# Transformer layer with self-attention, cross-attention, MLP and a closing cross-attention

A Trainium2 kernel in raw Bass, and a series of changes to it. Each change is traced through the code, then its result is given.

The kernel runs projection, attention, MLP and closing phases over four sequences, with one instruction stream per engine and semaphores as the only order between engines. In `attention_phase` each sequence has 64 score tiles of 128 by 512: `pe` forms a score in PSUM, the vector engine applies the mask into the eight-slot ring `tile` and adds `away`, the scalar engine takes the exponential, and `pe` transposes the result for the product with `v`. Tiles form four groups of 16. At the end of a group, `rowsum` is inverted, spread, transposed into `scale_bank` and multiplied into the context. The tail of a sequence, with its last group and four output tiles, runs in `late` between the steps of the next sequence.

## The inputs

The reference program's inputs, by name, type and shape:

~~~text
x: float32 [4, 512, 512]
ctx_2048: float32 [4, 512, 512]
mask_1x1xSxS2_fc1: float32 [1, 1, 512, 512]
mask_Bx1xSxS2_ff1: float32 [4, 1, 512, 512]
L0_xattn_ln1_s: float32 [512]
L0_xattn_ln1_b: float32 [512]
L0_xattn_w_qkv: float32 [512, 1536]
L0_xattn_b_qkv: float32 [1536]
L0_xattn_w_ao: float32 [512, 512]
L0_xattn_b_ao: float32 [512]
L0_xattn_ln2_s: float32 [512]
L0_xattn_ln2_b: float32 [512]
L0_xattn_w_q: float32 [512, 512]
L0_xattn_b_q: float32 [512]
L0_xattn_w_kv: float32 [512, 1024]
L0_xattn_b_kv: float32 [1024]
L0_xattn_w_co: float32 [512, 512]
L0_xattn_b_co: float32 [512]
L0_xattn_ln3_s: float32 [512]
L0_xattn_ln3_b: float32 [512]
L0_xattn_w1: float32 [512, 2048]
L0_xattn_b1: float32 [2048]
L0_xattn_w2: float32 [2048, 512]
L0_xattn_b2: float32 [512]
L1_xattn_w_q: float32 [512, 512]
L1_xattn_w_k: float32 [512, 512]
L1_xattn_w_v: float32 [512, 512]
L1_xattn_w_o: float32 [512, 512]
L1_xattn_alpha: float32 []
~~~

## The kernel

This version passes the check below. Parts that the changes do not touch are left out, as marked.

~~~python
from contextlib import ExitStack
import concourse.bass as bass
from concourse import mybir
F32 = mybir.dt.float32
F32R = mybir.dt.float32r
ALU = mybir.AluOpType
ACT = mybir.ActivationFunctionType
P = 128
B, S, H = 4, 512, 512
NH, HD = 16, 32
T = S // P
C = H // P
FF = 4 * H
M = FF // P
GH = P // HD
G = NH // GH
TILES = NH * T
EPS = 1e-5
HI, LO = 0, 1
PASSES = ((HI, HI), (LO, HI), (HI, LO))
def wait(eng, sem, value):
    if not isinstance(value, int) or value > 0:
        eng.wait_ge(sem, value)
def hold(dve, sem, value, cell):
    wait(dve, sem, value)
    dve.memset(cell, 0.0)
def over_batch(eng, step):
    step(0)
    with eng.Fori(1, B) as b:
        step(b)
class Place:
    def __init__(self, nc, ctx, phase):
        self.nc, self.ctx, self.phase, self.sems = nc, ctx, phase, []
    def sb(self, name, shape, dt=F32):
        return self.ctx.enter_context(self.nc.sbuf_tensor(f"{self.phase}_{name}", shape, dt))
    def sem(self, name):
        self.sems.append(self.ctx.enter_context(self.nc.semaphore(f"{self.phase}_{name}")))
        return self.sems[-1]
    def clear_sems(self):
        with self.nc.Block() as block:
            @block.sync
            def _(sp):
                for s in self.sems:
                    sp.sem_clear(s)
def chunks(w):
    return w.rearrange("(c p) n -> p c n", p=P)
def tiles(x, b):
    return x[b, :, :].rearrange("(t p) n -> p t n", p=P)
def row(v, n):
    return v.rearrange("(a n) -> a n", a=1).broadcast_to([P, n])
def project_phase(nc, name, ps, ident, x, norm, transposed, natural, scratch):
    blocks = [w for w, _, _ in transposed] + [w for w, _ in natural]
    nb, nt = len(blocks), len(transposed)
    outs = nb * G
    with ExitStack() as ctx, ExitStack() as work:
# ... lines 56 to 93 left out
        def _(sp):
            loads = [(staged[:, i], chunks(blocks[i])) for i in range(nb)]
            loads += [(bcol[:, i, :], bias) for i, (_, bias, _) in enumerate(transposed)]
            loads += [(brow[:], row(bias, H)) for _, bias in natural]
            if norm:
                loads += [(ln_s[:], norm[0]), (ln_b[:], norm[1])]
            sp.dma_start(xt[:], tiles(x, 0)).then_inc(x_in, 16)
            for to, src in loads:
                sp.dma_start(to, src).then_inc(w_in, 16)
            def step(b):
                if not isinstance(b, int):
                    if norm:
                        wait(sp, normed, b * T)
                    else:
                        wait(sp, turned, b * C)
                    sp.dma_start(xt[:], tiles(x, b)).then_inc(x_in, 16)
                for n in range(outs):
                    wait(sp, ready, b * outs + n + 1)
                    blk, g = divmod(n, G)
                    if blk < nt:
                        to = scratch["heads"][transposed[blk][2], b, g, :, :, :]
                        sp.dma_start(to.rearrange("k p n -> p k n"), out[:, n % 4].bitcast(F32))\
                          .then_inc(stored[n % 4], 16)
                    else:
                        sp.dma_start(scratch["v"][b, :, g, :], out[:, n % 4, 0, :].bitcast(F32))\
                          .then_inc(stored[n % 4], 16)
            over_batch(sp, step)
            for s in stored:
                sp.wait_ge(s, 16 * B * outs // 4)
        @block.scalar
        def _(act):
            n_in = 16 * (nb + nt + len(natural) + (2 if norm else 0))
            act.wait_ge(w_in, n_in)
            for i in range(nb):
                act.activation(w[:, i, HI], staged[:, i], ACT.Copy).then_inc(w_hi, 1)
            act.wait_ge(eps_set, 1)
            def step(b):
                if norm:
                    act.wait_ge(stat, b * (2 * T + 1) + 2 * T)
                    act.activation(std[:], mv[:, :, 1], ACT.Sqrt, bias=eps[:, 0:1]).then_inc(std_done, 1)
                for c in range(C):
                    n = b * C + c
                    wait(act, cut, n - 1)
                    act.wait_ge(turned, n + 1)
                    if norm:
                        act.activation(full[:, c % 2], turn_bank(c), ACT.Identity, bias=ln_b[:, c:c + 1],
                                       scale=ln_s[:, c:c + 1]).then_inc(full_done, 1)
                    else:
                        act.activation(full[:, c % 2], turn_bank(c), ACT.Copy).then_inc(full_done, 1)
                for n in range(nt * G):
                    blk, g = divmod(n, G)
                    use = b * (outs // 4) + n // 4
                    wait(act, stored[n % 4], 16 * use)
                    act.wait_ge(made, b * outs + n + 1)
                    act.activation(out[:, n % 4, HI], made_bank(n), ACT.Identity, bias=bcol[:, blk, g:g + 1])\
                       .then_inc(rounded, 1)
            over_batch(act, step)
        @block.vector
        def _(dve):
            dve.memset(eps[:], EPS).then_inc(eps_set, 1)
            dve.wait_ge(w_in, 16 * (nb + nt + len(natural) + (2 if norm else 0)))
            for i in range(nb):
                dve.wait_ge(w_hi, i + 1)
                dve.tensor_tensor(w[:, i, LO], staged[:, i], w[:, i, HI].bitcast(F32), ALU.subtract)\
                   .then_inc(w_lo, 1)
            def step(b):
                dve.wait_ge(x_in, 16 * b + 16)
                if norm:
                    done = b * (2 * T + 1)
                    for t in range(T):
                        dve.bn_stats(stats[:, t, :], xt[:, t, :]).then_inc(stat, 1)
                    hold(dve, stat, done + T, held[:, 0:1])
                    for t in range(T):
                        dve.bn_aggr(mv[:, t, :], stats[:, t, :]).then_inc(stat, 1)
                    dve.wait_ge(std_done, b + 1)
                    dve.reciprocal(rstd[:], std[:]).then_inc(stat, 1)
                    dve.wait_ge(stat, done + 2 * T + 1)
                    wait(dve, turned, b * C)
                    for t in range(T):
# ... lines 173 to 197 left out
        def _(pe):
            def step(b):
                for c in range(C):
                    n = b * C + c
                    wait(pe, full_done, n - 1)
                    if c == 0:
                        if norm:
                            pe.wait_ge(normed, b * T + T)
                        else:
                            pe.wait_ge(x_in, 16 * b + 16)
                    for t in range(T):
                        mm = pe.transpose(turn_bank(c)[:, t * P:(t + 1) * P], xh[:, t, c * P:(c + 1) * P], ident[:])
                    mm.then_inc(turned, 1)
                pe.wait_ge(cut, b * C + C)
                pe.wait_ge(w_lo, nb)
                for n in range(outs):
                    blk, g = divmod(n, G)
                    wait(pe, ready, b * outs + n - 3)
                    k = 0
                    for c in range(C):
                        for a, m in PASSES:
                            part = slice(g * P, (g + 1) * P)
                            if blk < nt:
                                lhsT, rhs = w[:, blk, a, c, part], xT[:, m, c, :]
                            else:
                                lhsT, rhs = xT[:, a, c, part], w[:, blk, m, c, :]
                            mm = pe.matmul(made_bank(n), lhsT, rhs, start=(k == 0), stop=(k == 3 * C - 1))
                            k += 1
                    mm.then_inc(made, 1)
            over_batch(pe, step)
        work.close()
        pl.clear_sems()
def attention_phase(nc, name, ps, ident, scratch, q_slot, k_slot, mask, w_o, b_o, x, x_out):
    per_seq_mask = mask.shape[0] == B
    SLOTS = 8
    RING = 8
    ADD_LAG = 2
    LAG = 4
    TAKE_LAG = LAG - 1
    with ExitStack() as ctx, ExitStack() as work:
        pl = Place(nc, ctx, name)
        qs = pl.sb("qs", [3 * HD, SLOTS, S], F32R)
        ks = pl.sb("ks", [3 * HD, SLOTS, S], F32R)
        v = pl.sb("v", [P, T, H])
        msk = pl.sb("msk", [P, T, S])
        away = pl.sb("away", [P, T, S])
# ... lines 244 to 252 left out
        cn = pl.sb("cn", [P, S])
        cT = pl.sb("cT", [P, 2, G, S], F32R)
        w = pl.sb("w", [P, 2, C, H], F32R)
        xt = pl.sb("xt", [P, T, H])
        brow = pl.sb("brow", [P, H])
        xo = pl.sb("xo", [P, 2, H])
        staged = pT[:, 0, :, 0, :]
        w_in, w_hi, w_lo = pl.sem("w_in"), pl.sem("w_hi"), pl.sem("w_lo")
        head_in = [pl.sem(f"head_in{i}") for i in range(SLOTS)]
        v_in, mask_in, x_in = pl.sem("v_in"), pl.sem("mask_in"), pl.sem("x_in")
        away_done = pl.sem("away_done")
        scores = pl.sem("scores")
        masked = pl.sem("masked")
        added = pl.sem("added")
        probs = pl.sem("probs")
        turned = pl.sem("turned")
        taken = pl.sem("taken")
        ones_set = pl.sem("ones_set")
        inv_done = pl.sem("inv_done")
        spread_done = pl.sem("spread_done")
        scale_turned = pl.sem("scale_turned")
        scale_done = pl.sem("scale_done")
        ctx_made = pl.sem("ctx_made")
        ctx_done = pl.sem("ctx_done")
        ctx_hi, ctx_lo = pl.sem("ctx_hi"), pl.sem("ctx_lo")
        with_bias = pl.sem("with_bias")
        out_made = pl.sem("out_made")
        out_ready = pl.sem("out_ready")
        stored = [pl.sem(f"stored{i}") for i in range(2)]
        score_bank = lambda i: ps[:, i % 2, :]
        turn_bank = lambda i: ps[:, 2 + i % 2, :]
        out_bank = lambda i: ps[:, 4 + i % 2, :]
        ctx_bank = ps[:, 6, :]
        scale_bank = ps[:, 7, :]
        block = work.enter_context(nc.Block())
        def over_sequences(eng, step, late):
            step(0, None)
            with eng.Fori(1, B) as b:
                step(b, b - 1)
            for i in range(TILES):
                late(B - 1, i)
        PV_AT = LAG + 3
        @block.sync
        def _(sp):
            sp.dma_start(staged, chunks(w_o)).then_inc(w_in, 16)
            sp.dma_start(brow[:], row(b_o, H)).then_inc(w_in, 16)
            if not per_seq_mask:
                sp.dma_start(msk[:], tiles(mask[:, 0], 0)).then_inc(mask_in, 16)
            def store(b):
                for t in range(T):
                    wait(sp, out_ready, b * T + t + 1)
                    sp.dma_start(x_out[b, t * P:(t + 1) * P, :], xo[:, t % 2, :]).then_inc(stored[t % 2], 16)
            def late(b, i):
                if i == 32:
                    store(b)
            def step(b, before):
                if per_seq_mask:
                    wait(sp, masked, b * TILES)
                    wait(sp, away_done, b)
                    sp.dma_start(msk[:], tiles(mask[:, 0], b)).then_inc(mask_in, 16)
                for h in range(NH):
                    g, j = divmod(h, GH)
                    s, mine = h % SLOTS, slice(j * HD, (j + 1) * HD)
                    wait(sp, scores, b * TILES + (h - SLOTS + 1) * T)
                    q, k = (scratch["heads"][n, b, g, :, mine, :] for n in (q_slot, k_slot))
                    sp.dma_start(qs[0:2 * HD, s].bitcast(F32), q)\
                      .then_inc(head_in[s], 16)
                    sp.dma_start(qs[2 * HD:3 * HD, s].bitcast(F32), q[HI]).then_inc(head_in[s], 16)
                    sp.dma_start(ks[0:HD, s].bitcast(F32), k[HI]).then_inc(head_in[s], 16)
                    sp.dma_start(ks[HD:3 * HD, s].bitcast(F32), k).then_inc(head_in[s], 16)
                    if h == 4:
                        wait(sp, ctx_made, b * G)
                        sp.dma_start(v[:], scratch["v"][b, :, :, :]).then_inc(v_in, 16)
                    if before is not None and h == 8:
                        late(before, 32)
                    if h == 9:
                        wait(sp, out_ready, b * T)
                        sp.dma_start(xt[:], tiles(x, b)).then_inc(x_in, 16)
            over_sequences(sp, step, late)
            for s in stored:
                sp.wait_ge(s, 16 * B * T // 2)
        @block.gpsimd
        def _(pool):
            def spread_group(b, g):
                wait(pool, inv_done, b * G + g + 1)
                wait(pool, scale_turned, b * G + g)
                for t in range(T):
                    pool.tensor_tensor(spread[:, t], inv[:, :, t:t + 1].broadcast_to([P, GH, HD]), ones[:],
                                       ALU.mult).then_inc(spread_done, 1)
            def rest_of_group(b, g):
                wait(pool, ctx_hi, b * G + g + 1)
                pool.tensor_tensor(cT[:, LO, g], cn[:], cT[:, HI, g].bitcast(F32), ALU.subtract).then_inc(ctx_lo, 1)
            def late(b, i):
                if i == 4:
                    spread_group(b, G - 1)
                if i == 8:
                    rest_of_group(b, G - 1)
            def step(b, before):
                if before is not None:
                    late(before, 4)
                    late(before, 8)
                for g in range(G - 1):
                    spread_group(b, g)
                    rest_of_group(b, g)
                wait(pool, x_in, 16 * b + 16)
                for t in range(T):
                    pool.tensor_tensor(xt[:, t, :], xt[:, t, :], brow[:], ALU.add).then_inc(with_bias, 1)
            pool.memset(ones[:], 1.0).then_inc(ones_set, 1)
            pool.wait_ge(ones_set, 1)
            pool.wait_ge(w_in, 32)
            over_sequences(pool, step, late)
        @block.scalar
        def _(act):
            def end_group(b, g, i):
                if i == 8:
                    wait(act, scale_turned, b * G + g + 1)
                    wait(act, ctx_done, b * G + g)
                    act.activation(scale[:], scale_bank, ACT.Copy).then_inc(scale_done, 1)
                if i == 11:
                    wait(act, ctx_done, b * G + g + 1)
                    if g == 0:
                        wait(act, out_made, b * T)
                    act.activation(cT[:, HI, g], cn[:], ACT.Copy).then_inc(ctx_hi, 1)
            def take(b, n):
                h, t = divmod(n, T)
                g, j = divmod(h, GH)
                if n % (GH * T) == 0:
                    wait(act, ctx_made, b * G + g - 1)
                act.wait_ge(turned, b * TILES + n + 1)
                act.activation(pT[:, g % 2, j, :, t * P:(t + 1) * P],
                               turn_bank(n).rearrange("p (k q) -> p k q", k=T), ACT.Copy).then_inc(taken, 1)
            def late(b, i):
                if i < TAKE_LAG:
                    take(b, TILES - TAKE_LAG + i)
                if i < GH * T:
                    end_group(b, G - 1, i)
            def step(b, before):
                for i in range(TILES):
                    h, t = divmod(i, T)
                    g, j = divmod(h, GH)
                    if t == 0 and j == 0:
                        wait(act, inv_done, b * G + g - 1)
                    act.wait_ge(added, b * TILES + i + 1)
                    act.activation(tile[:, i % RING], tile[:, i % RING], ACT.Exp, scale=-1.0,
                                   bias=least[:, i % RING:i % RING + 1],
                                   accum_out=rowsum[:, g % 2, j, t:t + 1]).then_inc(probs, 1)
                    if before is not None:
                        late(before, i)
                    if i >= TAKE_LAG:
                        take(b, i - TAKE_LAG)
                    if g > 0:
                        end_group(b, g - 1, i % (GH * T))
            act.wait_ge(w_in, 32)
            act.activation(w[:, HI], staged, ACT.Copy).then_inc(w_hi, 1)
            act.wait_ge(w_lo, 1)
            over_sequences(act, step, late)
        @block.vector
        def _(dve):
            def add(b, n):
                t = n % T
                dve.tensor_tensor_reduce(out=tile[:, n % RING], in0=tile[:, n % RING], in1=away[:, t, :],
                                         scale=1.0, scalar=3.0e38, op0=ALU.add, op1=ALU.min,
                                         accum_out=least[:, n % RING:n % RING + 1]).then_inc(added, 1)
            def end_group(b, g, i):
                if i == 4:
                    wait(dve, probs, b * TILES + (g + 1) * GH * T)
                    wait(dve, spread_done, (b * G + g) * T)
                    dve.reciprocal(inv[:], rowsum[:, g % 2]).then_inc(inv_done, 1)
                if i == 10:
                    wait(dve, scale_done, b * G + g + 1)
                    wait(dve, ctx_made, b * G + g + 1)
                    wait(dve, ctx_lo, b * G + g)
                    dve.tensor_tensor(cn[:], ctx_bank, scale[:], ALU.mult).then_inc(ctx_done, 1)
            def out_tile(b, t):
                wait(dve, with_bias, b * T + t + 1)
                wait(dve, stored[t % 2], 16 * (b * (T // 2) + t // 2))
                wait(dve, out_made, b * T + t + 1)
                dve.tensor_tensor(xo[:, t % 2], out_bank(t), xt[:, t, :], ALU.add).then_inc(out_ready, 1)
            def late(b, i):
                if i < GH * T:
                    end_group(b, G - 1, i)
                if i in (16, 20, 24, 28):
                    out_tile(b, (i - 16) // 4)
            def last_adds(b):
                hold(dve, masked, b * TILES + TILES, held[:, 0:1])
                add(b, TILES - 2)
                add(b, TILES - 1)
            def make_away(b):
                wait(dve, added, b * TILES)
                dve.wait_ge(mask_in, 16 * b + 16)
                dve.tensor_scalar(away[:], msk[:], -10000.0, 10000.0, ALU.mult, ALU.add).then_inc(away_done, 1)
                hold(dve, away_done, b + 1, held[:, 1:2])
            def step(b, before):
                if per_seq_mask or before is None:
                    if before is not None:
                        last_adds(before)
                    make_away(b)
                for i in range(TILES):
                    wait(dve, turned, b * TILES + i - RING + 1)
                    wait(dve, scores, b * TILES + i + 1)
                    wait(dve, masked, b * TILES + i - ADD_LAG + 1)
                    dve.scalar_tensor_tensor(tile[:, i % RING], score_bank(i), -float(HD) ** -0.5, msk[:, i % T, :],
                                             ALU.mult, ALU.mult).then_inc(masked, 1)
                    if i >= ADD_LAG:
                        add(b, i - ADD_LAG)
                    elif before is not None and not per_seq_mask:
                        add(before, TILES + i - ADD_LAG)
                    if before is not None:
                        late(before, i)
                    if i >= GH * T:
                        end_group(b, i // (GH * T) - 1, i % (GH * T))
            dve.wait_ge(w_hi, 1)
            dve.tensor_tensor(w[:, LO], staged, w[:, HI].bitcast(F32), ALU.subtract).then_inc(w_lo, 1)
            step(0, None)
            with dve.Fori(1, B) as b:
                step(b, b - 1)
            last_adds(B - 1)
            for i in range(TILES):
                late(B - 1, i)
        @block.tensor
        def _(pe):
            def turn(b, n):
                wait(pe, taken, b * TILES + n - 1)
                wait(pe, probs, b * TILES + n + 1)
                for k in range(T):
                    mm = pe.transpose(turn_bank(n)[:, k * P:(k + 1) * P], tile[:, n % RING, k * P:(k + 1) * P], ident[:])
                mm.then_inc(turned, 1)
            def end_group(b, g, i):
                if i == 7:
                    wait(pe, spread_done, (b * G + g + 1) * T)
                    wait(pe, scale_done, b * G + g)
                    for t in range(T):
                        mm = pe.transpose(scale_bank[:, t * P:(t + 1) * P],
                                          spread[:, t].rearrange("p j d -> p (j d)"), ident[:])
                    mm.then_inc(scale_turned, 1)
                if i == PV_AT:
                    if g == 0:
                        wait(pe, v_in, 16 * b + 16)
                    wait(pe, ctx_done, b * G + g)
                    wait(pe, taken, b * TILES + (g + 1) * GH * T)
                    for k in range(T):
                        for j in range(GH):
                            h = g * GH + j
                            mm = pe.matmul(ctx_bank[j * HD:(j + 1) * HD, :], v[:, k, h * HD:(h + 1) * HD],
                                           pT[:, g % 2, j, k, :], start=(k == 0), stop=(k == T - 1))
                    mm.then_inc(ctx_made, 1)
            def out_tile(b, t):
                wait(pe, ctx_lo, b * G + G)
                wait(pe, out_ready, b * T + max(t - 1, 0))
                n = 0
                for c in range(C):
                    for a, m in PASSES:
                        mm = pe.matmul(out_bank(t), cT[:, a, c, t * P:(t + 1) * P], w[:, m, c, :],
                                       start=(n == 0), stop=(n == 3 * C - 1))
                        n += 1
                mm.then_inc(out_made, 1)
            def late(b, i):
                if i < LAG:
                    turn(b, TILES - LAG + i)
                if i < GH * T:
                    end_group(b, G - 1, i)
                if i in (15, 19, 23, 27):
                    out_tile(b, (i - 15) // 4)
            def step(b, before):
                for i in range(TILES):
                    h, t = divmod(i, T)
                    s = h % SLOTS
                    if t == 0:
                        use = b * (NH // SLOTS) + h // SLOTS + 1
                        pe.wait_ge(head_in[s], 64 * use)
                    wait(pe, masked, b * TILES + i - 1)
                    pe.matmul(score_bank(i), qs[:, s, t * P:(t + 1) * P], ks[:, s, :], start=True, stop=True)\
                      .then_inc(scores, 1)
                    if before is not None:
                        late(before, i)
                    if i >= LAG:
                        turn(b, i - LAG)
                    if i >= GH * T:
                        end_group(b, i // (GH * T) - 1, i % (GH * T))
            over_sequences(pe, step, late)
        work.close()
        pl.clear_sems()
def mlp_phase(nc, name, ps, ident, x, norm, w1, b1, w2, b2, x_out):
    with ExitStack() as ctx, ExitStack() as work:
        pl = Place(nc, ctx, name)
        w1s = pl.sb("w1s", [P, 2, C, FF], F32R)
        w2s = pl.sb("w2s", [P, 2, M, H], F32R)
        staged = pl.sb("staged", [P, 2, FF])
        xt = pl.sb("xt", [P, T, H])
        stats = pl.sb("stats", [P, T, 6])
        mv = pl.sb("mv", [P, T, 2])
        std = pl.sb("std", [P, T])
        rstd = pl.sb("rstd", [P, T])
        eps = pl.sb("eps", [P, 1])
        held = pl.sb("held", [P, 1])
        ln_s = pl.sb("ln_s", [P, C])
        ln_b = pl.sb("ln_b", [P, C])
        b1c = pl.sb("b1c", [P, M])
        brow = pl.sb("brow", [P, H])
        xT = pl.sb("xT", [P, 2, C, S], F32R)
        gel = pl.sb("gel", [P, 2, S])
        hT = pl.sb("hT", [P, 2, 2, S], F32R)
        xo = pl.sb("xo", [P, 2, H])
        xh = staged[:, 0].rearrange("p (t n) -> p t n", t=T)
# ... lines 557 to 568 left out
        out_ready = pl.sem("out_ready")
        stored = [pl.sem(f"stored{i}") for i in range(2)]
        turn_bank = lambda n: ps[:, n % 2, :]
        hid_bank = lambda n: ps[:, 2 + n % 2, :]
        out_bank = lambda t: ps[:, 4 + t, :]
        PIECES = 2 * C
        w1_piece = lambda n, part: w1s[:, part, n, :]
        w2_piece = lambda n, part: w2s[:, part, (n - C) * T:(n - C + 1) * T, :].rearrange("p m n -> p (m n)")
        piece = lambda n, part: w1_piece(n, part) if n < C else w2_piece(n, part)
        block = work.enter_context(nc.Block())
        @block.sync
        def _(sp):
            for n in range(PIECES):
                wait(sp, w_lo, n - 1)
                if n < C:
                    src = w1[n * P:(n + 1) * P, :]
                    to = staged[:, n % 2]
                else:
                    src = w2[(n - C) * FF // C:(n - C + 1) * FF // C, :].rearrange("(m p) n -> p m n", p=P)
                    to = staged[:, n % 2].rearrange("p (m n) -> p m n", n=H)
                sp.dma_start(to, src).then_inc(staged_in[n % 2], 16)
                if n == 0:
                    for to, src in ((ln_s[:], norm[0]), (ln_b[:], norm[1]),
                                    (b1c[:], b1), (brow[:], row(b2, H))):
                        sp.dma_start(to, src).then_inc(par_in, 16)
            def step(b):
                wait(sp, out_ready, b * T)
                sp.dma_start(xt[:], tiles(x, b)).then_inc(x_in, 16)
                for t in range(T):
                    sp.wait_ge(out_ready, b * T + t + 1)
                    sp.dma_start(x_out[b, t * P:(t + 1) * P, :], xo[:, t % 2, :]).then_inc(stored[t % 2], 16)
            over_batch(sp, step)
            for s in stored:
                sp.wait_ge(s, 16 * B * T // 2)
        @block.gpsimd
        def _(pool):
            def step(b):
                pool.wait_ge(normed, b * T + T)
                for t in range(T):
                    pool.tensor_tensor(xt[:, t, :], xt[:, t, :], brow[:], ALU.add).then_inc(with_bias, 1)
            pool.wait_ge(par_in, 64)
            over_batch(pool, step)
        @block.scalar
        def _(act):
            act.wait_ge(par_in, 64)
            act.wait_ge(eps_set, 1)
            for n in range(PIECES):
                act.wait_ge(staged_in[n % 2], 16 * (n // 2 + 1))
                act.activation(piece(n, HI), staged[:, n % 2], ACT.Copy).then_inc(w_hi, 1)
            act.wait_ge(w_lo, PIECES)
            def step(b):
                act.wait_ge(stat, b * (2 * T + 1) + 2 * T)
                act.activation(std[:], mv[:, :, 1], ACT.Sqrt, bias=eps[:, 0:1]).then_inc(std_done, 1)
                for c in range(C):
                    n = b * C + c
                    wait(act, cut, n - 1)
                    act.wait_ge(turned, n + 1)
                    act.activation(full[:, c % 2], turn_bank(c), ACT.Identity, bias=ln_b[:, c:c + 1],
                                   scale=ln_s[:, c:c + 1]).then_inc(full_done, 1)
                for m in range(M):
                    n = b * M + m
                    wait(act, gel_cut, n - 1)
                    act.wait_ge(hid_made, n + 1)
                    act.activation(gel[:, m % 2], hid_bank(m), ACT.Gelu_apprx_tanh, bias=b1c[:, m:m + 1])\
                       .then_inc(gel_done, 1)
            over_batch(act, step)
        @block.vector
        def _(dve):
            dve.memset(eps[:], EPS).then_inc(eps_set, 1)
            for n in range(PIECES):
                dve.wait_ge(w_hi, n + 1)
                dve.tensor_tensor(piece(n, LO), staged[:, n % 2], piece(n, HI).bitcast(F32), ALU.subtract)\
                   .then_inc(w_lo, 1)
            dve.wait_ge(w_lo, PIECES)
            def step(b):
                done = b * (2 * T + 1)
                dve.wait_ge(x_in, 16 * b + 16)
                for t in range(T):
                    dve.bn_stats(stats[:, t, :], xt[:, t, :]).then_inc(stat, 1)
                hold(dve, stat, done + T, held[:, 0:1])
                for t in range(T):
                    dve.bn_aggr(mv[:, t, :], stats[:, t, :]).then_inc(stat, 1)
                dve.wait_ge(std_done, b + 1)
                dve.reciprocal(rstd[:], std[:]).then_inc(stat, 1)
                dve.wait_ge(stat, done + 2 * T + 1)
                wait(dve, turned, b * C)
                for t in range(T):
                    dve.tensor_scalar(xh[:, t, :], xt[:, t, :], mv[:, t, 0:1], rstd[:, t:t + 1],
                                      ALU.subtract, ALU.mult).then_inc(normed, 1)
# ... lines 658 to 675 left out
                for t in range(T):
                    wait(dve, stored[t % 2], 16 * (b * (T // 2) + t // 2))
                    dve.tensor_tensor(xo[:, t % 2], out_bank(t), xt[:, t, :], ALU.add).then_inc(out_ready, 1)
            over_batch(dve, step)
        @block.tensor
        def _(pe):
            pe.wait_ge(w_lo, PIECES)
            def step(b):
                pe.wait_ge(normed, b * T + T)
                for c in range(C):
                    wait(pe, full_done, b * C + c - 1)
                    for t in range(T):
                        mm = pe.transpose(turn_bank(c)[:, t * P:(t + 1) * P], xh[:, t, c * P:(c + 1) * P], ident[:])
                    mm.then_inc(turned, 1)
                pe.wait_ge(cut, b * C + C)
                for m in range(M + 2):
                    if m < M:
                        wait(pe, gel_done, b * M + m - 1)
                        n = 0
                        for c in range(C):
                            for a, r in PASSES:
                                mm = pe.matmul(hid_bank(m), w1s[:, a, c, m * P:(m + 1) * P], xT[:, r, c, :],
                                               start=(n == 0), stop=(n == 3 * C - 1))
                                n += 1
                        mm.then_inc(hid_made, 1)
                    k = m - 2
                    if k >= 0:
                        if k == 0:
                            wait(pe, out_ready, b * T)
                        pe.wait_ge(gel_cut, b * M + k + 1)
                        for t in range(T):
                            for n, (a, r) in enumerate(PASSES):
                                mm = pe.matmul(out_bank(t), hT[:, k % 2, a, t * P:(t + 1) * P], w2s[:, r, k, :],
                                               start=(k == 0 and n == 0), stop=(k == M - 1 and n == 2))
                        mm.then_inc(hid_used, 1)
            over_batch(pe, step)
        work.close()
        pl.clear_sems()
def last_phase(nc, name, ps, ident, x, enc, w_q, w_k, w_v, w_o, alpha, x_out):
    with ExitStack() as ctx, ExitStack() as work:
        pl = Place(nc, ctx, name)
        ws = pl.sb("ws", [P, 4, C, H])
        woT = pl.sb("woT", [P, C, H])
        kq = pl.sb("kq", [P, 2, C, H], F32R)
        vo = pl.sb("vo", [P, 2, C, H], F32R)
        al = pl.sb("al", [P, 1])
        xt = pl.sb("xt", [P, 2, T, H])
        xT = pl.sb("xT", [P, 2, 2, C, S], F32R)
        gT = pl.sb("gT", [P, 2, C, S], F32R)
# ... lines 725 to 746 left out
        inv_done, by_done = pl.sem("inv_done"), pl.sem("by_done")
        p_turned, p_hi, p_cut = pl.sem("p_turned"), pl.sem("p_hi"), pl.sem("p_cut")
        delta = pl.sem("delta")
        out_ready = pl.sem("out_ready")
        stored = [pl.sem(f"stored{i}") for i in range(2)]
        N_PRE = 3 * C
        bank2 = lambda n: ps[:, n % 2, :]
        bank4 = lambda n: ps[:, 4 + n % 4, :]
        score_bank = lambda t: ps[:, 2 + t % 2, :]
        block = work.enter_context(nc.Block())
        @block.sync
        def _(sp):
            for i, w in enumerate((w_q, w_k, w_v, w_o)):
                sp.dma_start(ws[:, i], chunks(w)).then_inc(w_in, 16)
            sp.dma_start(al[:], alpha.rearrange("(a n) -> a n", a=1).broadcast_to([P, 1])).then_inc(w_in, 16)
            def step(b):
                wait(sp, turned, b * 2 * C)
                sp.dma_start(xt[:, 1], tiles(enc, b)).then_inc(e_in, 16)
                wait(sp, out_ready, b * T)
                sp.dma_start(xt[:, 0], tiles(x, b)).then_inc(x_in, 16)
                for t in range(T):
                    sp.wait_ge(out_ready, b * T + t + 1)
                    sp.dma_start(x_out[b, t * P:(t + 1) * P, :], xo[:, t % 2, :]).then_inc(stored[t % 2], 16)
            over_batch(sp, step)
            for s in stored:
                sp.wait_ge(s, 16 * B * T // 2)
        @block.scalar
        def _(act):
            for n in range(N_PRE):
                i, c = divmod(n, C)
                act.wait_ge(pre_made, n + 1)
                to = woT[:, c, :] if i == 0 else (kq, vo)[i - 1][:, HI, c, :]
                act.activation(to, bank4(n), ACT.Copy).then_inc(pre_hi, 1)
            def step(b):
                for n in range(2 * C):
                    act.wait_ge(turned, b * 2 * C + n + 1)
                    if n == 0:
                        wait(act, scores, b * T)
                    act.activation(xT[:, 1 - n // C, HI, n % C], bank2(n), ACT.Copy).then_inc(turn_hi, 1)
                for n in range(2 * C):
                    act.wait_ge(made, b * 2 * C + n + 1)
                    if n == 0:
                        wait(act, delta, b * T)
                    to = gT[:, HI, n, :] if n < C else u[:, HI, n - C, :]
                    act.activation(to, bank4(n), ACT.Copy).then_inc(made_hi, 1)
                for t in range(T):
                    act.wait_ge(least_done, b * T + t + 1)
                    if t == 0:
                        wait(act, inv_done, b)
                    act.activation(sc[:, t], sc[:, t], ACT.Exp, scale=-1.0, bias=least[:, t:t + 1],
                                   accum_out=rowsum[:, t:t + 1]).then_inc(probs, 1)
                for t in range(T):
                    wait(act, delta, b * T + t - 1)
                    act.wait_ge(p_turned, b * T + t + 1)
                    act.activation(pT[:, t % 2, HI].rearrange("p k q -> p (k q)"), bank2(t), ACT.Copy)\
                       .then_inc(p_hi, 1)
            over_batch(act, step)
        @block.vector
        def _(dve):
# ... lines 806 to 812 left out
            def step(b):
# ... lines 814 to 831 left out
                for t in range(T + 1):
# ... lines 833 to 839 left out
                    else:
# ... lines 841 to 843 left out
                        dve.scalar_tensor_tensor(xo[:, k % 2], bank4(k), by[:, k:k + 1], xt[:, 0, k, :],
                                                 ALU.mult, ALU.add).then_inc(out_ready, 1)
            over_batch(dve, step)
        @block.tensor
        def _(pe):
            pe.wait_ge(w_in, 80)
            for n in range(N_PRE):
# ... lines 851 to 858 left out
                else:
                    if i == 2 and c == 0:
                        pe.wait_ge(pre_hi, C)
                    for k in range(C):
# ... lines 863 to 866 left out
                        mm = pe.matmul(bank4(n), lhsT, rhs, start=(k == 0), stop=(k == C - 1))
                mm.then_inc(pre_made, 1)
            pe.wait_ge(pre_done, 2 * C)
            def product(bank, stationary, moving):
# ... lines 871 to 876 left out
            def step(b):
                for n in range(2 * C):
# ... lines 879 to 882 left out
                    if n == C:
                        pe.wait_ge(x_in, 16 * b + 16)
                    wait(pe, cut, b * 2 * C + n - 1)
                    for t in range(T):
                        mm = pe.transpose(bank2(n)[:, t * P:(t + 1) * P], xt[:, which, t, c * P:(c + 1) * P], ident[:])
                    mm.then_inc(turned, 1)
                pe.wait_ge(cut, b * 2 * C + 2 * C)
                for n in range(2 * C):
                    wait(pe, made_cut, b * 2 * C + n - 3)
                    wait(pe, out_ready, b * T)
                    part = slice((n % C) * P, (n % C + 1) * P)
                    if n < C:
                        mm = product(bank4(n), lambda a, c: kq[:, a, c, part], lambda r, c: xT[:, 1, r, c, :])
                    else:
                        mm = product(bank4(n), lambda a, c: xT[:, 1, a, c, part], lambda r, c: vo[:, r, c, :])
                    mm.then_inc(made, 1)
                for t in range(T):
                    pe.wait_ge(made_cut, b * 2 * C + C)
# ... lines 901 to 905 left out
                def turn(t):
                    pe.wait_ge(probs, b * T + t + 1)
                    wait(pe, p_cut, b * T + t - 1)
                    for k in range(T):
                        mm = pe.transpose(bank2(t)[:, k * P:(k + 1) * P], sc[:, t, k * P:(k + 1) * P], ident[:])
                    mm.then_inc(p_turned, 1)
                turn(0)
                for t in range(T):
                    if t + 1 < T:
                        turn(t + 1)
                    pe.wait_ge(p_cut, b * T + t + 1)
                    product(bank4(t), lambda a, c: pT[:, t % 2, a, c, :], lambda r, c: u[:, r, c, :]).then_inc(delta, 1)
            over_batch(pe, step)
def layer_and_cross_attention_kernel(nc, a, out):
    with ExitStack() as ctx:
        scratch = {
            "heads": nc.dram_tensor("heads", [4, B, G, 2, P, S], F32, kind="Internal").ap(),
            "v": nc.dram_tensor("v_scratch", [B, P, T, H], F32, kind="Internal").ap(),
        }
        cross = {
            "heads": scratch["heads"],
            "v": nc.dram_tensor("cross_v_scratch", [B, P, T, H], F32, kind="Internal").ap(),
        }
        x1 = nc.dram_tensor("x1", [B, S, H], F32, kind="Internal").ap()
        x2 = nc.dram_tensor("x2", [B, S, H], F32, kind="Internal").ap()
        x3 = nc.dram_tensor("x3", [B, S, H], F32, kind="Internal").ap()
        ps = ctx.enter_context(nc.psum_tensor("ps", [P, 8, S], F32))
        ident = ctx.enter_context(nc.sbuf_tensor("ident", [P, P], F32))
        zeroed = ctx.enter_context(nc.semaphore("zeroed"))
        ident_set = ctx.enter_context(nc.semaphore("ident_set"))
        with nc.Block() as block:
            @block.gpsimd
            def _(pool):
                nc.gpsimd.memset(ident[:], 0.0).then_inc(zeroed, 1)
                pool.wait_ge(zeroed, 1)
                nc.gpsimd.affine_select(out=ident[:], in_=ident[:], compare_op=ALU.not_equal, fill=1.0, base=0,
                                        pattern=[[-1, P]], channel_multiplier=1).then_inc(ident_set, 1)
                pool.wait_ge(ident_set, 1)
# ... lines 944 to 964 left out
_INS = ["x", "ctx_2048", "mask_1x1xSxS2_fc1", "mask_Bx1xSxS2_ff1", "L0_xattn_ln1_s", "L0_xattn_ln1_b",
# ... lines 966 to 969 left out
_COLUMNS = ["L0_xattn_ln1_s", "L0_xattn_ln1_b", "L0_xattn_b_qkv", "L0_xattn_ln2_s", "L0_xattn_ln2_b",
            "L0_xattn_b_q", "L0_xattn_b_kv", "L0_xattn_ln3_s", "L0_xattn_ln3_b", "L0_xattn_b1"]
def kernel(**inputs):
# ... lines 973 to 980 left out
    for name, a in given.items():
        a = _np.ascontiguousarray(a)
        arrays[f"in_{name}"] = a
        args[name] = nc.dram_tensor(f"in_{name}", a.shape, _mybir.dt.from_np(a.dtype), kind="ExternalInput").ap()
    out = nc.dram_tensor("out_0", (B, S, H), F32, kind="ExternalOutput").ap()
# ... lines 986 to 989 left out
~~~

## The check

Each version is built for the chip and then run in the instruction-level simulator with its race detector on. The run must end, and the outputs must be finite and agree with the reference within bounds. A version can fail by a data race (a PSUM bank conflict among them), a semaphore race, a deadlock, NaN or inf, wrong values, a read of memory that it has not written, or a refusal by the build. The simulator fills memory that was never written with NaN and refuses most reads of bytes that still belong to an earlier tile.

## Change 1, to the kernel above

~~~diff
--- before.py
+++ after.py
@@ -231,7 +231,8 @@
     per_seq_mask = mask.shape[0] == B
     SLOTS = 8
     RING = 8
-    ADD_LAG = 2
+    BANKS = 3
+    ADD_LAG = 1
     LAG = 4
     TAKE_LAG = LAG - 1
     with ExitStack() as ctx, ExitStack() as work:
@@ -279,11 +280,12 @@
         out_made = pl.sem("out_made")
         out_ready = pl.sem("out_ready")
         stored = [pl.sem(f"stored{i}") for i in range(2)]
-        score_bank = lambda i: ps[:, i % 2, :]
-        turn_bank = lambda i: ps[:, 2 + i % 2, :]
-        out_bank = lambda i: ps[:, 4 + i % 2, :]
+        score_bank = lambda i: ps[:, i % BANKS, :]
+        turn_bank = lambda i: ps[:, BANKS + i % BANKS, :]
         ctx_bank = ps[:, 6, :]
-        scale_bank = ps[:, 7, :]
+        out_bank = scale_bank = ps[:, 7, :]
+        def last_user(i):
+            return i - BANKS if i >= BANKS else max(k for k in range(-BANKS, 0) if (k + TILES) % BANKS == i)
         block = work.enter_context(nc.Block())
         def over_sequences(eng, step, late):
             step(0, None)
@@ -292,6 +294,7 @@
             for i in range(TILES):
                 late(B - 1, i)
         PV_AT = LAG + 3
+        OUT_AT = (14, 18, 22, 29)
         @block.sync
         def _(sp):
             sp.dma_start(staged, chunks(w_o)).then_inc(w_in, 16)
@@ -364,11 +367,11 @@
         @block.scalar
         def _(act):
             def end_group(b, g, i):
-                if i == 8:
+                if i == 9:
                     wait(act, scale_turned, b * G + g + 1)
                     wait(act, ctx_done, b * G + g)
                     act.activation(scale[:], scale_bank, ACT.Copy).then_inc(scale_done, 1)
-                if i == 11:
+                if i == 13:
                     wait(act, ctx_done, b * G + g + 1)
                     if g == 0:
                         wait(act, out_made, b * T)
@@ -418,7 +421,7 @@
                     wait(dve, probs, b * TILES + (g + 1) * GH * T)
                     wait(dve, spread_done, (b * G + g) * T)
                     dve.reciprocal(inv[:], rowsum[:, g % 2]).then_inc(inv_done, 1)
-                if i == 10:
+                if i == 12:
                     wait(dve, scale_done, b * G + g + 1)
                     wait(dve, ctx_made, b * G + g + 1)
                     wait(dve, ctx_lo, b * G + g)
@@ -427,16 +430,16 @@
                 wait(dve, with_bias, b * T + t + 1)
                 wait(dve, stored[t % 2], 16 * (b * (T // 2) + t // 2))
                 wait(dve, out_made, b * T + t + 1)
-                dve.tensor_tensor(xo[:, t % 2], out_bank(t), xt[:, t, :], ALU.add).then_inc(out_ready, 1)
+                dve.tensor_tensor(xo[:, t % 2], out_bank, xt[:, t, :], ALU.add).then_inc(out_ready, 1)
             def late(b, i):
                 if i < GH * T:
                     end_group(b, G - 1, i)
-                if i in (16, 20, 24, 28):
-                    out_tile(b, (i - 16) // 4)
+                if i - 1 in OUT_AT:
+                    out_tile(b, OUT_AT.index(i - 1))
             def last_adds(b):
                 hold(dve, masked, b * TILES + TILES, held[:, 0:1])
-                add(b, TILES - 2)
-                add(b, TILES - 1)
+                for n in range(TILES - ADD_LAG, TILES):
+                    add(b, n)
             def make_away(b):
                 wait(dve, added, b * TILES)
                 dve.wait_ge(mask_in, 16 * b + 16)
@@ -472,15 +475,16 @@
         @block.tensor
         def _(pe):
             def turn(b, n):
-                wait(pe, taken, b * TILES + n - 1)
+                wait(pe, taken, b * TILES + last_user(n) + 1)
                 wait(pe, probs, b * TILES + n + 1)
                 for k in range(T):
                     mm = pe.transpose(turn_bank(n)[:, k * P:(k + 1) * P], tile[:, n % RING, k * P:(k + 1) * P], ident[:])
                 mm.then_inc(turned, 1)
             def end_group(b, g, i):
-                if i == 7:
+                if i == 10:
                     wait(pe, spread_done, (b * G + g + 1) * T)
-                    wait(pe, scale_done, b * G + g)
+                    if g == 0:
+                        wait(pe, out_ready, (b - 1) * T + T - 1)
                     for t in range(T):
                         mm = pe.transpose(scale_bank[:, t * P:(t + 1) * P],
                                           spread[:, t].rearrange("p j d -> p (j d)"), ident[:])
@@ -498,11 +502,13 @@
                     mm.then_inc(ctx_made, 1)
             def out_tile(b, t):
                 wait(pe, ctx_lo, b * G + G)
-                wait(pe, out_ready, b * T + max(t - 1, 0))
+                next_scale = t == T - 1 and not isinstance(b, int)
+                wait(pe, scale_done, b * G + G + next_scale)
+                wait(pe, out_ready, b * T + t)
                 n = 0
                 for c in range(C):
                     for a, m in PASSES:
-                        mm = pe.matmul(out_bank(t), cT[:, a, c, t * P:(t + 1) * P], w[:, m, c, :],
+                        mm = pe.matmul(out_bank, cT[:, a, c, t * P:(t + 1) * P], w[:, m, c, :],
                                        start=(n == 0), stop=(n == 3 * C - 1))
                         n += 1
                 mm.then_inc(out_made, 1)
@@ -511,8 +517,8 @@
                     turn(b, TILES - LAG + i)
                 if i < GH * T:
                     end_group(b, G - 1, i)
-                if i in (15, 19, 23, 27):
-                    out_tile(b, (i - 15) // 4)
+                if i in OUT_AT:
+                    out_tile(b, OUT_AT.index(i))
             def step(b, before):
                 for i in range(TILES):
                     h, t = divmod(i, T)
@@ -520,7 +526,7 @@
                     if t == 0:
                         use = b * (NH // SLOTS) + h // SLOTS + 1
                         pe.wait_ge(head_in[s], 64 * use)
-                    wait(pe, masked, b * TILES + i - 1)
+                    wait(pe, masked, b * TILES + last_user(i) + 1)
                     pe.matmul(score_bank(i), qs[:, s, t * P:(t + 1) * P], ks[:, s, :], start=True, stop=True)\
                       .then_inc(scores, 1)
                     if before is not None:
~~~

The change gives scores and turns three PSUM banks each, puts `out_bank` and `scale_bank` in bank 7, sets `ADD_LAG` to 1 and reschedules the group ends. Two things are to be checked: whether each write to bank 7 follows the last read of its previous content without a cycle of waits, and whether `last_user` names the tile that last held each rotating bank, across sequences too.

With `before` set, bank 7 holds in turn group 3's scale (pe step 10), output tiles 0 to 2 (14, 18, 22), group 0's scale (26), output tile 3 (29), and the scales of groups 1 and 2 (42, 58). `out_tile` waits for `scale_done` and for `out_ready` at `b * T + t`. Group 0 waits for three `out_ready` counts. Head 9 is loaded only after `store(before)` saw all four, and pe needs that head at step 36, before group 1. Groups 2 and 3 follow the `ctx_done` wait at `PV_AT`, behind products that waited for `scale_done`.

The copy at act step 9 needs add 9, issued at dve step 10, before dve's `scale_done` wait at 12. Tile 0's `ctx_lo` needs add 13 at dve step 14, whose score pe issues ahead of `out_tile`. No circle forms.

Since 64 % 3 = 1, tiles 61, 62 and 63 used slots 1, 2 and 0. `last_user` gives -3 for tile 1, -2 for 2, -1 for 0, otherwise `i - 3`; adding one counts that tile's reader.

Verdict: it passes the check.

Result: the version passed the check.

## Change 2, on top of change 1

~~~diff
--- before.py
+++ after.py
@@ -434,12 +434,12 @@
             def late(b, i):
                 if i < GH * T:
                     end_group(b, G - 1, i)
-                if i - 1 in OUT_AT:
-                    out_tile(b, OUT_AT.index(i - 1))
+                if i in (16, 20, 24, 28):
+                    out_tile(b, (i - 16) // 4)
             def last_adds(b):
                 hold(dve, masked, b * TILES + TILES, held[:, 0:1])
-                for n in range(TILES - ADD_LAG, TILES):
-                    add(b, n)
+                add(b, TILES - 2)
+                add(b, TILES - 1)
             def make_away(b):
                 wait(dve, added, b * TILES)
                 dve.wait_ge(mask_in, 16 * b + 16)
@@ -481,7 +481,7 @@
                     mm = pe.transpose(turn_bank(n)[:, k * P:(k + 1) * P], tile[:, n % RING, k * P:(k + 1) * P], ident[:])
                 mm.then_inc(turned, 1)
             def end_group(b, g, i):
-                if i == 10:
+                if i == 8:
                     wait(pe, spread_done, (b * G + g + 1) * T)
                     if g == 0:
                         wait(pe, out_ready, (b - 1) * T + T - 1)
~~~

The change returns the vector engine's `out_tile` calls to steps 16, 20, 24 and 28, writes out two adds in `last_adds`, and moves the scale transposes to step 8. Two things are to be checked: whether `out_tile` at step 28 can receive the `out_made` that `pe` issues at step 29, and whether `step` and `last_adds` together add `away` to each tile exactly once.

The vector engine's `out_tile(b, 3)` at step 28 waits for `out_made` from pe step 29. Pe gets there through score 29, which needs `masked` for tile 26. Its `scale_done` count comes from act step 25, behind add 25 at dve step 26, and its `out_ready` count from dve step 24. All lie before dve step 28, so that wait is met.

`ADD_LAG` is 1. In `step`, `add(b, i - ADD_LAG)` for i from 1 to 63 covers tiles 0 to 62. `last_adds` then issues `add(b, TILES - 2)`, tile 62 again, and tile 63: 65 adds for 64 tiles. `add` reads and writes `tile[:, n % RING]` in place. Between the two adds of tile 62 stands only the `hold` on `masked`, raised by a product issued before the first of them; nothing there waits for `added`.

So the second add reads its slot unordered after the first add's write. Its doubled `away` and its extra `added` count, which releases the last `ACT.Exp` too early, follow only once it has run.

Verdict: it fails with a data race.

Result: the version failed with a data race.

~~~text
RaceCondition: Single-core race (core 0)
READ(self_att_tile) without proper synchronization with prior op WRITE(self_att_tile) which is DVE instruction #1017, but this READ is only synchronized with DVE instructions through #1016.
Prior Instruction I-3743 : DVE TENSOR_TENSOR_REDUCE_ADD_MIN out=[dt.float32@self_att_tile_set+3072:[[4096, 128], [1, 512]], dt.float32@self_att_least_set+6:[[8, 128], [1, 1]]] in=[dt.float32@self_att_tile_set+3072:[[4096, 128], [1, 512]], dt.float32@self_att_away_set+1024:[[2048, 128], [1, 512]], 300000000000000000000000000000000000000, 1] isa_opcode=174 verify=True op_name=TENSOR_TENSOR_REDUCE_ADD_MIN rd1_en=True subdim=0 shape=CustomDveShape.TTSS imm2=0.0 row=1 perf_max=0 stateful=False 
[cut]
~~~

## Change 3, on top of change 1

~~~diff
--- before.py
+++ after.py
@@ -481,10 +481,9 @@
                     mm = pe.transpose(turn_bank(n)[:, k * P:(k + 1) * P], tile[:, n % RING, k * P:(k + 1) * P], ident[:])
                 mm.then_inc(turned, 1)
             def end_group(b, g, i):
-                if i == 10:
+                if i == 7:
                     wait(pe, spread_done, (b * G + g + 1) * T)
-                    if g == 0:
-                        wait(pe, out_ready, (b - 1) * T + T - 1)
+                    wait(pe, scale_done, b * G + g)
                     for t in range(T):
                         mm = pe.transpose(scale_bank[:, t * P:(t + 1) * P],
                                           spread[:, t].rearrange("p j d -> p (j d)"), ident[:])
~~~

The change moves the scale transposes from step 10 to step 7 and replaces the `out_ready` wait for group 0 with a `scale_done` wait for every group. Two things are to be checked: whether the vector engine has read `out_tile` 2 from bank 7 before group 0's transposes write there, and whether each `scale_done` wait can be met by a copy that does not depend on it.

Pe issues `out_tile` 2 of the previous sequence at step 22, and the vector engine reads it from `out_bank` at its step 23. Group 0's transposes now stand at pe step 23 and write the same bank 7. By then score 23 has waited for `masked` of tile 20, turn 19 for an `ACT.Exp` behind add 19 at dve step 20, and `spread_done` goes back to `inv_done` of dve step 20. `out_tile` 2 itself waited for `out_ready` of tiles 0 and 1. The new `scale_done` wait counts group 3's copy at act step 9. None reaches dve step 23, and the waits at `PV_AT` come after the transposes.

The `scale_done` waits can be met: the copy for the group before needs `scale_turned` at `b * G + g` and an earlier `ctx_done`, nothing from group `g`'s own transposes.

Thus the matmuls raise `out_made`, pe goes on to overwrite bank 7, and the vector engine's add to `xo` reads that bank with nothing between them, so output tile 2 can be lost.

Verdict: it fails with a data race.

Result: the version failed with a data race.

~~~text
PsumBankConflict: PSUM bank conflict (core 0): DVE READ(ps) and the earlier PE WRITE(ps) both use PSUM bank 7, partitions 0-31, and nothing orders them: the earlier instruction is PE instruction #1632 and engine DVE is only synchronized with PE instructions through #1624. Two engines may not access one 2048-byte PSUM bank within the same 32-partition quadrant at the same time, reads included and whether or not their bytes overlap (here partitions 0-127 on PE and 0-127 on DVE): the bank is one single-ported RAM per partition and the hardware does not arbitrate. On trn2 the NEFF runs to completion and NRT reports TRAINIUM_NC_ERROR_TYPE_PSUM_COLLISION (NRT_EXEC_COMPLETED_WITH_ERR, code 1004), a colliding read can return corrupted data and a colliding Activation or DVE write is mostly dropped; measured for every pairing of a PE write, an Activation read or write and a DVE read or write in one block, clean across quadrants and across banks. Order the two with a semaphore wait, or put them on different banks. (neuron-cc's scheduler fences such pairs, in a pass concourse does not run; Tile serializes the accesses to each PSUM bank.)
[cut]
~~~

## Change 4, to the kernel above

~~~diff
--- before.py
+++ after.py
@@ -292,6 +292,7 @@
             for i in range(TILES):
                 late(B - 1, i)
         PV_AT = LAG + 3
+        OUT_AT = (14, 18, 22, 29)
         @block.sync
         def _(sp):
             sp.dma_start(staged, chunks(w_o)).then_inc(w_in, 16)
@@ -308,7 +309,6 @@
             def step(b, before):
                 if per_seq_mask:
                     wait(sp, masked, b * TILES)
-                    wait(sp, away_done, b)
                     sp.dma_start(msk[:], tiles(mask[:, 0], b)).then_inc(mask_in, 16)
                 for h in range(NH):
                     g, j = divmod(h, GH)
~~~

The change adds a constant `OUT_AT` to `attention_phase` and removes the wait on `away_done` before `msk` is loaded for the next sequence. Two things are to be checked: whether `masked` at `b * TILES` implies that `make_away` of the previous sequence has finished reading `msk`, and whether the `out_tile` steps of `pe` and `dve` still pair up with `OUT_AT` defined.

`masked` is raised once by each `scalar_tensor_tensor`, 64 times per sequence. The sync engine's `wait(sp, masked, b * TILES)` therefore needs all 64 of sequence `b - 1`, each of which reads `msk`. On the vector queue `make_away` of that sequence stands in front of them and ends in `hold(dve, away_done, b + 1, held[:, 1:2])`, a wait for its own `tensor_scalar`. No product starts before `away_done` has risen, so `masked` at `b * TILES` already implies `away_done` at `b`. The adds still to come in `last_adds` read `away`, which the load does not touch.

The two `late` functions keep literal tuples: pe issues `out_tile` at 15, 19, 23 and 27, and dve at 16, 20, 24 and 28, with `t` from 0 to 3 on both. Dve waits for `out_made` at `b * T + t + 1`. Pe waits for `out_ready` at `b * T + max(t - 1, 0)`, which covers tile `t - 2`, the last in that one of the two banks. For `t` = 2 and 3 that tile was added seven steps before, for 0 and 1 with the sequence before, so the pairing holds.

Verdict: it passes the check.

Result: the version passed the check.

## Change 5, to the kernel above

~~~diff
--- before.py
+++ after.py
@@ -478,9 +478,10 @@
                     mm = pe.transpose(turn_bank(n)[:, k * P:(k + 1) * P], tile[:, n % RING, k * P:(k + 1) * P], ident[:])
                 mm.then_inc(turned, 1)
             def end_group(b, g, i):
-                if i == 7:
+                if i == 8:
                     wait(pe, spread_done, (b * G + g + 1) * T)
-                    wait(pe, scale_done, b * G + g)
+                    if g == 0:
+                        wait(pe, out_ready, (b - 1) * T + T - 1)
                     for t in range(T):
                         mm = pe.transpose(scale_bank[:, t * P:(t + 1) * P],
                                           spread[:, t].rearrange("p j d -> p (j d)"), ident[:])
~~~

The change moves the scale transposes from step 7 to step 8 and replaces their `scale_done` wait with an `out_ready` wait for group 0 only. Two things are to be checked: whether an earlier wait on `pe` already implies that `scale_bank` was copied out before the transposes overwrite it, and whether the vector engine can reach the `out_ready` count without anything that follows those transposes.

At `PV_AT` = `LAG + 3` = 7, one step before the transposes of the same group, pe executes `wait(pe, ctx_done, b * G + g)`. The product that raises `ctx_done` to that number belongs to the group before, and dve issued it after waiting for `scale_done` at `b * G + g`. That count is raised by the completed `act.activation(scale[:], scale_bank, ACT.Copy)`. So bank 7 has been copied out before step 8 writes it, for group 0 through group 3 of the previous sequence.

Group 0's transposes stand at pe step 24 and need `out_ready` at `(b - 1) * T + T - 1`, the third output tile, added at dve step 24. That step needs score 24, which pe issues at the head of its step 24, and `out_made` from pe step 23. Its `stored[0]` count needs output tile 0, added at dve step 16, and dve's wait on group 0's `scale_done` stands later, at step 26. Nothing behind the transposes is involved. For `b` = 0 the value is -1, and `wait` skips it.

Verdict: it passes the check.

Result: the version passed the check.
